# A change to a kernel

A Trainium2 kernel in Tile. Each change is traced through the code before it is run; then its result is given, and at the end why.

## The inputs

The reference program's inputs, by name, type and shape:

~~~text
x: float32 [8, 256, 1024]
itok_B_0_23: int32 [8]
itok_B_2_6: int32 [8]
itok_B_4_50: int32 [8]
itok_B_3_7: int32 [8]
L0_cond_W: float32 [1024, 1024]
L0_cond_b: float32 [1024]
L0_cond_lora_As: float32 [32, 1024, 16]
L0_cond_lora_Bs: float32 [32, 16, 1024]
L1_cond_W_gate: float32 [2752, 1024]
L1_cond_W_up: float32 [2752, 1024]
L1_cond_W_down: float32 [1024, 2752]
L1_cond_A_gate: float32 [1, 16, 16, 1024]
L1_cond_B_gate: float32 [1, 16, 2752, 16]
L1_cond_A_up: float32 [1, 16, 16, 1024]
L1_cond_B_up: float32 [1, 16, 2752, 16]
L1_cond_A_down: float32 [1, 16, 16, 2752]
L1_cond_B_down: float32 [1, 16, 1024, 16]
L2_cond_A: float32 [64, 1024, 16]
L2_cond_B: float32 [64, 16, 1024]
L3_cond_A: float32 [8, 1024, 16]
L3_cond_B: float32 [8, 16, 1024]
~~~

## The kernel

This version passes the check below. Parts that the changes do not touch are left out, as marked.

~~~python
from collections import defaultdict, deque
from contextlib import ExitStack
import concourse.bass as bass
import concourse.tile as tile
from concourse import mybir
from concourse._compat import with_exitstack
F32 = mybir.dt.float32
I32 = mybir.dt.int32
AF = mybir.ActivationFunctionType
ALU = mybir.AluOpType
P = 128
D = 1024
NC = D // P
HC = NC // 2
NB = 8
S = 256
R = 16
SLOTS1 = 16
SLOTS2 = 64
TB = 1024
BB = TB // S
NBLK = NB * S // TB
NN = TB // 512
F = 2752
FC = 21
FR = F - FC * P
GROUPS = ((0, 4), (4, 8), (8, 12), (12, 16), (16, 20), (20, 21))
REST = len(GROUPS) - 1
KQ = 4
PLACE = {1: 0, 2: 1, 5: 2, 6: 3, 7: 4, 3: 5, 4: 6}
SLOT = {1: 0, 3: 1, 2: 2, 5: 3, 6: 4, 7: 5, 4: 6}
ORDER = (1, 2, 3, 5, 6, 7, 4)
HPLACE = {1: 0, 2: 1, 3: 2, 5: 3, 6: 4, 7: 5, 4: 6}
WPLACE = {5: 0, 6: 1, 7: 2, 3: 3}
SHARE = {1: 1.1, 2: 0.8, 3: 1.1, 5: 0.7, 6: 0.3, 7: 0.3, 4: 0.8}
SHARE_REST = {1: 0.5, 2: 0.3, 3: 0.5, 5: 0.3, 6: 0.2, 7: 0.2, 4: 0.3}
BIG = 2048
NBIG = 22
@with_exitstack
def kernel_body(
    ctx: ExitStack,
    tc: tile.TileContext,
    xT: bass.AP,
    tok0: bass.AP,
    tok1: bass.AP,
    tok2: bass.AP,
    tok3: bass.AP,
    w0: bass.AP,
    b0: bass.AP,
    a0: bass.AP,
    bb0: bass.AP,
    wgu: list,
    wrem: bass.AP,
    wd2: bass.AP,
    wd: list,
    wrest: bass.AP,
    ag: bass.AP,
    au: bass.AP,
    ad: list,
    bgu: list,
    bd: bass.AP,
    a23: bass.AP,
    a2s: bass.AP,
    bb2: bass.AP,
    bb3: bass.AP,
    outT: bass.AP,
):
    nc = tc.nc
    const = ctx.enter_context(tc.tile_pool(name="const", bufs=1))
    upool = ctx.enter_context(tc.tile_pool(name="u", bufs=NBIG))
    apool = ctx.enter_context(tc.tile_pool(name="a", bufs=5))
    adpool = ctx.enter_context(tc.tile_pool(name="ad", bufs=2))
    bpool = ctx.enter_context(tc.tile_pool(name="b", bufs=1))
    bgpool = ctx.enter_context(tc.tile_pool(name="bg", bufs=2))
    tpool = ctx.enter_context(tc.tile_pool(name="t", bufs=2))
    dram = ctx.enter_context(tc.tile_pool(name="dram", bufs=1, space=bass.MemoryType.DRAM))
    ps_a = ctx.enter_context(tc.tile_pool(name="ps_a", bufs=2, space=bass.MemoryType.PSUM))
    ps_b = ctx.enter_context(tc.tile_pool(name="ps_b", bufs=1, space=bass.MemoryType.PSUM))
    ps_c = ctx.enter_context(tc.tile_pool(name="ps_c", bufs=1, space=bass.MemoryType.PSUM))
    ps_l = ctx.enter_context(tc.tile_pool(name="ps_l", bufs=4, space=bass.MemoryType.PSUM))
    def big(name):
        return upool.tile([P, BIG], F32, tag="u", name=name)
    def bank(pool, name):
        return pool.tile([P, 512], F32, tag=pool.name, name=name)
    ids = const.tile([P, 4, NB], I32, tag="ids", name="ids")
    for j, tok in enumerate((tok0, tok1, tok2, tok3)):
        nc.scalar.dma_start(out=ids[:, j, :], in_=tok[None, :].to_broadcast([P, NB]))
    part = const.tile([P, 1], I32, tag="part", name="part")
    nc.gpsimd.iota(part, pattern=[[0, 1]], base=0, channel_multiplier=1)
    part_f = const.tile([P, 1], F32, tag="part_f", name="part_f")
    nc.vector.tensor_copy(part_f, part)
    rank = const.tile([P, 1], I32, tag="rank", name="rank")
    nc.vector.tensor_single_scalar(rank, part, R - 1, op=ALU.bitwise_and)
    rank_f = const.tile([P, 1], F32, tag="rank_f", name="rank_f")
    nc.vector.tensor_copy(rank_f, rank)
    odd = const.tile([P, 1], I32, tag="odd", name="odd")
    nc.vector.tensor_single_scalar(odd, part, R, op=ALU.bitwise_and)
    odd_f = const.tile([P, 1], F32, tag="odd_f", name="odd_f")
    nc.vector.tensor_copy(odd_f, odd)
    nc.vector.tensor_scalar_mul(odd_f, odd_f, 1.0 / R)
    even_f = const.tile([P, 1], F32, tag="even_f", name="even_f")
    nc.vector.tensor_scalar(even_f, odd_f, -1.0, 1.0, op0=ALU.mult, op1=ALU.add)
    mask = const.tile([P, 512], F32, tag="mask", name="mask")
    nc.vector.memset(mask, 1.0)
    nc.vector.tensor_scalar_mul(mask[:, :S], mask[:, :S], even_f)
    nc.vector.tensor_scalar_mul(mask[:, S:], mask[:, S:], odd_f)
    off_a = const.tile([P, 4, NB], I32, tag="off_a", name="off_a")
    nc.vector.tensor_scalar(off_a, ids, float(P), part_f, op0=ALU.mult, op1=ALU.add)
    pairs = ids.rearrange("p l (k q) -> p l k q", q=2)
    sel = const.tile([P, 4, NBLK * NN], I32, tag="sel", name="sel")
    nc.vector.tensor_sub(sel, pairs[:, :, :, 1], pairs[:, :, :, 0])
    nc.vector.scalar_tensor_tensor(
        sel, sel, odd_f, pairs[:, :, :, 0], op0=ALU.mult, op1=ALU.add
    )
    off_b = const.tile([P, 4, NBLK], I32, tag="off_b", name="off_b")
    sel_v = sel.rearrange("p l (k n) -> p l k n", n=NN)
    for r in range(4):
        rows = slice(32 * r, 32 * r + 32)
        nc.vector.tensor_copy(off_b[rows], sel_v[rows, :, :, r // 2])
    nc.vector.tensor_scalar(off_b, off_b, float(R), rank_f, op0=ALU.mult, op1=ALU.add)
    off_d = const.tile([P, NBLK], I32, tag="off_d", name="off_d")
    for r in range(4):
        rows = slice(32 * r, 32 * r + 32)
        nc.vector.tensor_copy(off_d[rows], sel_v[rows, 1, :, r % 2])
    nc.vector.tensor_scalar(off_d, off_d, float(R), rank_f, op0=ALU.mult, op1=ALU.add)
    off_23 = const.tile([P, NBLK], I32, tag="off_23", name="off_23")
    for r in range(4):
        rows = slice(32 * r, 32 * r + 32)
        nc.vector.tensor_copy(off_23[rows], sel_v[rows, 2 + r % 2, :, r // 2])
    nc.vector.tensor_scalar(off_23, off_23, float(R), rank_f, op0=ALU.mult, op1=ALU.add)
    for r in (1, 3):
        rows = slice(32 * r, 32 * r + 32)
        nc.vector.tensor_single_scalar(off_23[rows], off_23[rows], float(SLOTS2 * R), op=ALU.add)
    bias = const.tile([P, NC], F32, tag="bias", name="bias")
    nc.scalar.dma_start(out=bias, in_=b0)
    quad_f = const.tile([P, 1], F32, tag="quad_f", name="quad_f")
    for r in range(4):
        nc.vector.memset(quad_f[32 * r : 32 * r + 32], float(r))
    row_f = const.tile([P, 1], F32, tag="row_f", name="row_f")
    nc.vector.scalar_tensor_tensor(
        row_f, rank_f, 4.0, quad_f, op0=ALU.mult, op1=ALU.add
    )
    off_gx = const.tile([P, NBLK, 2, NN], I32, tag="off_gx", name="off_gx")
    for g in range(2):
# ... lines 145 to 149 left out
    )
    def gather(t, table, off):
        nc.gpsimd.indirect_dma_start(
            out=t,
            out_offset=None,
            in_=table,
            in_offset=bass.IndirectOffsetOnAxis(ap=off, axis=0),
        )
    def gather_a(table, layer, blk, name, pool=apool, tag="a", width=NC * R):
        t = pool.tile([P, BB * width], F32, tag=tag, name=name)
        t = t[:, : BB * table.shape[1]].rearrange("p (b w) -> p b w", b=BB)
        for q in range(BB):
            b = blk * BB + q
            gather(t[:, q, :], table, off_a[:, layer, b : b + 1])
        return t
    def gather_b(table, off, name):
        t = bpool.tile([P, D], F32, tag="b", name=name)
        gather(t, table, off)
        return t
    def rank_out(ps, scale, name):
        t = tpool.tile([P, 512], F32, tag="t", name=name)
        nc.vector.scalar_tensor_tensor(t, ps, scale, mask, op0=ALU.mult, op1=ALU.mult)
        return t
    def shrink_into(ps, r, a, chunks, c, n, src, start, stop):
        v = a.rearrange("p b (r c) -> p (b r) c", c=chunks)[:, 2 * n * R : 2 * (n + 1) * R, c]
        nc.tensor.matmul(
            ps[32 * r : 32 * r + 32, :], v, src, start=start, stop=stop, skip_group_check=True
        )
    def shrink(a, src, scale, name):
        ps = bank(ps_l, name)
        for c in range(HC):
            for r in range(4):
                k = (r % 2) * HC + c
                shrink_into(ps, r, a, NC, k, r // 2, src[k][r // 2], c == 0, c == HC - 1)
        return rank_out(ps, scale, f"{name}_s")
    def expand(ps, b, i, t, lo, hi, start=False):
        nc.tensor.matmul(
            ps,
            b[lo:hi, i * P : (i + 1) * P],
            t[lo:hi, :],
            start=start,
            stop=True,
            skip_group_check=True,
        )
    def copy(dst, src, scale=1.0):
        nc.scalar.activation(dst, src, AF.Identity, scale=scale)
    units = []
    pending = []
    beside = deque()
    class Unit:
        def __init__(self, name, emit, share):
            self.name, self.emit, self.share = name, emit, share
            self.ahead = []
            units.append(self)
        def before(self, k, slot, f):
            self.ahead.append((k, slot, f))
        def at(self, slot, f):
            self.ahead.append((0, slot, f))
    ready = set()
    def queue(key, *items):
        beside.extend(items)
        beside.append((0, lambda: ready.add(key)))
    def need(key):
        while key not in ready:
            beside.popleft()[1]()
    def in_turn(*sums):
        items = []
        for i, (start, first, second) in enumerate(sums):
            if i == 0:
                items.append((0, start))
            items.append((1.4, first))
            if i + 1 < len(sums):
                items.append((0, sums[i + 1][0]))
            items.append((1.4, second))
        return items
# ... lines 225 to 227 left out
        def start():
            held.append(like(bank(ps_l, f"{name}_1")))
            copy(held[0], b12)
        def first():
            (p1,) = held
            sub(t3, b22, p1)
            sub(p1, p1, b11)
        def second():
            (p1,) = held
            p2 = like(bank(ps_l, f"{name}_2"))
            sub(p2, b22, p1)
            copy(t1, p1)
            copy(t2, p2)
            sub(t4, b21, p2)
        return start, first, second
    def flush():
        while pending:
            pending.pop(0)()
    def weight_sums(engine, a11, a12, a21, a22, s):
        w = a11.shape[-1]
        s2, s3, s4 = (s[:, j * w : (j + 1) * w] for j in range(3))
        engine.tensor_sub(s3, a11, a21)
        engine.tensor_add(a21, a21, a22)
        engine.tensor_sub(s2, a21, a11)
        engine.tensor_sub(s4, a12, s2)
        return {1: a11, 2: a12, 3: s4, 4: a22, 5: a21, 6: s2, 7: s3}
    def product(ps, w, moving, j, start=False):
        for k, (v, m) in enumerate(zip(w, moving)):
            nc.tensor.matmul(
                ps,
                v[j],
                m[j],
                start=start and k == 0,
                stop=k == len(moving) - 1,
                skip_group_check=True,
            )
    class Quads:
        deep = 2
        columns = (1, 0)
# ... lines 267 to 284 left out
        ENDS = {2: (0, 0, "E"), 6: (0, 1, "Z"), 7: (1, 1, "Y"), 4: (1, 0, "X")}
        KEY = {1: "B11", 2: "B21", 3: "B22", 5: "B12", 6: "B11", 7: "T3", 4: "B21"}
        def load(self, key):
            t = big(f"w_{self.name}_{key}")[:, : self.nq * 1024]
            self.raw[key] = t
            self.load_raw(key, t)
        def load_tok(self, s):
            i = ORDER[s]
            self.tok[i] = []
            for kk in range(2):
                need((self.blk, PLACE[i], kk))
                t = big(f"tk_{self.name}_{s}_{kk}")[:, : 7 * S]
                nc.sync.dma_start(out=t, in_=toks[self.blk][PLACE[i], kk])
                self.tok[i].append(t)
        def weights(self, i):
            return self.raw[self.KEY[i]].rearrange("p (q s m) -> p q s m", q=self.nq, s=4)
        def outer(self, out, a, b, op):
            if out not in self.raw:
                self.raw[out] = big(f"w_{self.name}_{out}")[:, : self.nq * 1024]
            f = nc.gpsimd.tensor_sub if op == "sub" else nc.gpsimd.tensor_add
            for q in range(self.nq):
                c = slice(q * 1024, (q + 1) * 1024)
                f(self.raw[out][:, c], self.raw[a][:, c], self.raw[b][:, c])
        def inner_sums(self, s):
            i = ORDER[s]
            w = self.weights(i)
            t = big(f"sw_{self.name}_{s}")[:, : self.nq * 1024]
            t = t.rearrange("p (s q m) -> p s q m", s=4, q=self.nq)
            m11, m12, m21, m22 = (w[:, :, j, :] for j in range(4))
            s1, s2, s3, s4 = (t[:, j] for j in range(4))
            nc.gpsimd.tensor_add(s1, m21, m22)
            nc.gpsimd.tensor_sub(s2, s1, m11)
            nc.gpsimd.tensor_sub(s3, m11, m21)
            nc.gpsimd.tensor_sub(s4, m12, s2)
            self.sums[i] = {1: m11, 2: m12, 3: s4, 4: m22, 5: s1, 6: s2, 7: s3}
        def result(self, key):
            t = big(f"c_{self.name}_{key}")[:, : self.nq * 1024]
            self.c[key] = t.rearrange("p (q i j t) -> p q i j t", q=self.nq, i=2, j=2)
        def operands(self, i):
            w, tok = self.sums.pop(i), self.tok.pop(i)
            return (
                lambda j, q, kk: w[j][:, q, kk * P : (kk + 1) * P],
                lambda j, kk: tok[kk][:, SLOT[j] * S : (SLOT[j] + 1) * S],
            )
        def step(self, s, at):
# ... lines 330 to 332 left out
            def half(pool, name):
                t = pool.tile([P, 512], F32, tag=pool.name, name=f"{name}_{n}")
                return t[:, : nq * S].rearrange("p (q t) -> p q t", q=nq)
            def block(ps, j, start=False):
                for q in range(nq):
                    for kk in range(self.deep):
                        nc.tensor.matmul(
                            ps[:, q, :],
                            w(j, q, kk),
                            tok(j, kk),
                            start=start and q == 0 and kk == 0,
                            stop=kk == self.deep - 1,
                            skip_group_check=True,
                        )
# ... lines 347 to 359 left out
            def view(c, r, k):
                return c[:, :, r, self.columns[k], :]
            def first(r, k, ps):
                if old is None:
                    copy(view(out, r, k), ps)
                else:
                    nc.vector.tensor_add(view(out, r, k), view(old, r, k), ps)
            def more(r, k, ps):
                nc.vector.tensor_add(view(out, r, k), view(out, r, k), ps)
                whole(r, k)
            also = {5: ("Z", "Y"), 6: ("Z", "X"), 7: ("Y", "X")}.get(i)
            def whole(r, k):
                if also:
                    a, b = (view(self.c[x], r, k) for x in also)
                    nc.vector.tensor_add(a, a, b)
# ... lines 375 to 398 left out
            def last():
                block(pa, 4)
                first(1, 0, pa)
                whole(1, 0)
                if i in self.ENDS:
                    n, table, key = self.ENDS[i]
                    self.done(n, table, self.c.pop(key))
            pending.append(last)
    class Down(Quads):
        deep = KQ
        columns = (0, 1)
        LIE = {1: (0, 0), 5: (0, 1), 6: (1, 0), 3: (1, 1), 2: (2, 0), 7: (2, 1)}
        def __init__(self, blk, name, done):
            self.blk, self.name, self.nq, self.done = blk, name, 2, done
            self.c, self.w, self.h, self.both = {}, {}, {}, {}
            self.units = []
            for s in range(len(ORDER)):
                u = Unit(f"{name}_{s}", lambda at, s=s: self.step(s, at), 0.7)
                u.before(2, 5, lambda s=s: self.load_first(s))
                u.before(1, 0, lambda s=s: self.load_second(s))
                u.before(1, 1, lambda s=s: self.sum_weights(s))
                u.before(1, 2, lambda s=s: self.sum_tokens(s))
                u.at(0, lambda s=s: need((self.name, s)))
                self.units.append(u)
        def source(self, i, k):
            c = slice(k * 1024, (k + 1) * 1024)
            if i in WPLACE:
                return wsum[WPLACE[i], :, c]
            return wd2[{1: 0, 2: 1, 4: 3}[i], :, c]
        def tiles(self, kind, s, count):
            return [
                big(f"{kind}{j}_{self.name}_{s}").rearrange("p (a c) -> p a c", a=2)
                for j in range(count)
            ]
        def load_first(self, s):
            i = ORDER[s]
            w, h = self.tiles("dw", s, 2), self.tiles("dh", s, 2)
            self.w[s], self.h[s] = w, h
            tok = hk[self.blk][HPLACE[i]]
            nc.sync.dma_start(out=w[0][:, 0], in_=self.source(i, 0))
            nc.sync.dma_start(out=w[0][:, 1], in_=self.source(i, 2))
            nc.sync.dma_start(out=h[0], in_=tok[:, 0:2])
            nc.sync.dma_start(out=h[1][:, 1], in_=tok[:, 3])
        def load_second(self, s):
            i = ORDER[s]
            self.w[s] += self.tiles("dx", s, 1)
            self.h[s] += self.tiles("dk", s, 1)
            both = self.both[s] = self.tiles("db", s, 1)[0]
            nc.sync.dma_start(out=both[:, 1], in_=self.source(i, 3))
            nc.sync.dma_start(out=self.w[s][2][:, 0], in_=self.source(i, 1))
            nc.sync.dma_start(out=self.h[s][2][:, 0], in_=hk[self.blk][HPLACE[i]][:, 2])
        def sum_weights(self, s):
            w = self.w[s]
            a11, a21, a12, a22 = w[0][:, 0], w[0][:, 1], w[2][:, 0], self.both[s][:, 1]
            s2, s4, s3 = w[1][:, 0], w[1][:, 1], w[2][:, 1]
            nc.gpsimd.tensor_sub(s3, a11, a21)
            nc.gpsimd.tensor_add(a21, a21, a22)
            nc.gpsimd.tensor_sub(s2, a21, a11)
            nc.gpsimd.tensor_sub(s4, a12, s2)
# ... lines 458 to 473 left out
            def place(tiles, j, a):
                if j == 4:
                    return both[:, a]
                t, b = self.LIE[j]
                return tiles[t][:, b]
            def weights(j, q, kk):
                return place(w, j, 1).rearrange("p (k q m) -> p k q m", k=KQ, q=2)[:, kk, q]
            def tokens(j, kk):
                return place(h, j, 0).rearrange("p (k t) -> p k t", k=KQ)[:, kk]
            return weights, tokens
    toks = [
        dram.tile([7, 2, P, 7 * S], F32, tag=f"toks{b}", name=f"toks{b}") for b in range(NBLK)
# ... lines 486 to 488 left out
        def add(cost, f):
            items.append((cost, f))
        def outer():
            for n in ("sa", "sb"):
                t[n] = big(f"{n}_{blk}_{kk}").rearrange("p (i c t) -> p i c t", i=2, c=2)
# ... lines 494 to 496 left out
            def start():
                for x in (a, b):
                    held.append(bank(ps_l, f"pq_{blk}_{kk}_{c}_{len(held)}"))
                    copy(held[-1], x[0])
            def first():
                p1, p2 = held
                nc.vector.tensor_sub(t["sb"][:, 0, c], p1, b[0])
                nc.vector.tensor_add(p2, p2, b[1])
            def second():
                p1, p2 = held
                copy(t["sa"][:, 0, c], p2)
                nc.vector.tensor_sub(p1, p2, a[0])
                copy(t["sa"][:, 1, c], p1)
                nc.vector.tensor_sub(t["sb"][:, 1, c], a[1], p1)
# ... lines 511 to 532 left out
            def store():
                nc.sync.dma_start(
                    out=toks[blk][place : place + count, kk, :, 3 * S :].rearrange("i p t -> p i t"),
                    in_=t[n, "t"].rearrange("p i s t -> p i (s t)"),
                )
                ready.update((blk, k, kk) for k in range(place, place + count))
# ... lines 539 to 552 left out
    x1d = [
        dram.tile([NN, 2, P, BIG], F32, tag=f"x1d{b}", name=f"x1d{b}") for b in range(NBLK)
    ]
    hd = [dram.tile([NN, P, BIG], F32, tag=f"hd{b}", name=f"hd{b}") for b in range(NBLK)]
    hk = [
        dram.tile([7, P, 4, KQ * S], F32, tag=f"hk{b}", name=f"hk{b}") for b in range(NBLK)
    ]
    wsum = dram.tile([4, P, 2 * BIG], F32, tag="wsum", name="wsum")
    def sum_down(c):
        t = big(f"wo_{c}").rearrange("p (j c) -> p j c", j=4)
        cols = slice(c * 512, (c + 1) * 512)
        nc.gpsimd.dma_start(out=t, in_=wd2[:, :, cols].rearrange("j p c -> p j c"))
        a11, a12, a21, a22 = (t[:, j] for j in range(4))
        nc.gpsimd.tensor_add(a22, a21, a22)
        nc.gpsimd.tensor_sub(a21, a11, a21)
        nc.gpsimd.tensor_sub(a11, a22, a11)
        nc.gpsimd.tensor_sub(a12, a12, a11)
        for j, x in enumerate((a22, a11, a21, a12)):
            nc.gpsimd.dma_start(out=wsum[j, :, cols], in_=x)
    sts = [{} for _ in range(NBLK)]
    arrival = [c + h for c in range(HC) for h in (0, HC)]
    def layer0(blk):
        st = sts[blk]
        def load_x():
            st["x"] = xs = [[None] * NN for _ in range(NC)]
            t = {}
            for n in range(NN):
                for h in range(2):
                    t[n, h] = big(f"x_{blk}_{n}_{h}").rearrange("p (c t) -> p c t", c=HC)
                for i, k in enumerate(arrival):
                    xs[k][n] = t[n, k // HC][:, k % HC, :]
                    at = blk * TB + n * 512
                    (nc.sync, nc.scalar)[i % 2 if blk == 0 else 0].dma_start(
                        out=xs[k][n], in_=xT[k * P : (k + 1) * P, at : at + 512]
                    )
            st["a0"] = gather_a(a0, 0, blk, f"a0_{blk}")
            st["b0"] = gather_b(bb0, off_b[:, 0, blk : blk + 1], f"b0_{blk}")
        def sum_x(c):
            xs = st["x"]
            t = big(f"xt_{blk}_{c}").rearrange("p (j t) -> p j t", j=4)
            b = xs[c] + xs[c + HC]
            t1, t2, t3, t4 = (t[:, j] for j in range(4))
            nc.vector.tensor_sub(t3, b[3], b[1])
            nc.vector.tensor_sub(t1, b[1], b[0])
            nc.vector.tensor_add(t2, t3, b[0])
            nc.vector.tensor_sub(t4, b[2], t2)
            st.setdefault("xm", {})[c] = {
                1: b[0], 2: b[2], 3: b[3], 4: t[:, 3], 5: t[:, 0], 6: t[:, 1], 7: t[:, 2]
            }
        def x1(k, n):
            key = "x1", n, k % 2
            if key not in st:
                st[key] = big(f"x1_{blk}_{n}_{k % 2}").rearrange(
                    "p (i c t) -> p i c t", i=2, c=2
                )
            return st[key][:, k // HC, (k // 2) % 2, :]
        def load_w(o):
            t = big(f"w0_{blk}_{o}").rearrange("p (j k) -> p j k", j=2)
            for j in range(2):
                nc.sync.dma_start(out=t[:, j], in_=w0[o + j * HC].rearrange("p c m -> p (c m)"))
            st["w", o] = t
        def sum_w(o):
            t = st["w", o]
            a = [t[:, j, h * 512 : (h + 1) * 512] for j in (0, 1) for h in (0, 1)]
            w = weight_sums(nc.vector, *a, big(f"sw0_{blk}_{o}"))
            st["ws", o] = [
                {j: x[:, c * P : (c + 1) * P] for j, x in w.items()} for c in range(HC)
            ]
        def first_shrink():
            st["t0"] = shrink(st["a0"], st["x"], 2.0, f"t0_{blk}")
        def with_bias(k, n, ps):
            nc.vector.scalar_tensor_tensor(
                x1(k, n), ps, bias[:, k : k + 1], st["x"][k][n], op0=ALU.add, op1=ALU.add
            )
        def more(k, n, ps):
            nc.vector.tensor_add(x1(k, n), x1(k, n), ps)
        def finished(kk):
            for n in range(NN):
                nc.sync.dma_start(
                    out=x1d[blk][n, kk], in_=st["x1", n, kk].rearrange("p i c t -> p (i c t)")
                )
            if blk == 0:
                beside.extend(prepare_tokens(blk, kk, [st["x1", n, kk] for n in range(NN)]))
        def plain(o, at):
            p, x = o + HC, st["x"]
            pss = {}
            at(0)
            for n in range(NN):
                for j in (o, p):
                    pss[j, n] = bank((ps_a, ps_l)[n], f"pp_{blk}_{j}_{n}")
                for i, c in enumerate(arrival):
                    for j in (o, p):
                        nc.tensor.matmul(
                            pss[j, n],
                            st["w", o][:, j // HC, c * P : (c + 1) * P],
                            x[c][n],
                            start=i == 0,
                            stop=i == NC - 1,
                        )
            first_shrink()
            for j in (o, p):
                for n in range(NN):
                    expand(pss[j, n], st["b0"], j, st["t0"], 64 * n, 64 * n + 64)
            for j in (o, p):
                for n in range(NN):
                    with_bias(j, n, pss[j, n])
            at(1)
            at(2)
            at(3)
            at(4)
        def job(o, at):
            p = o + HC
            w, moving = st["ws", o], [st["xm"][c] for c in range(HC)]
            n = f"0_{blk}_{o}"
            at(0)
            flush()
            pa, pc = bank(ps_a, f"pa_{n}"), bank(ps_c, f"pc_{n}")
            product(pa, w, moving, 1, True)
            with_bias(o, 0, pa)
            at(1)
            product(pc, w, moving, 5, True)
            with_bias(p, 1, pc)
            at(2)
# ... lines 676 to 682 left out
            at(5)
            pb = bank(ps_b, f"pb_{n}")
            product(pb, w, moving, 2, True)
            at(6)
            product(pa, w, moving, 4)
            pl = bank(ps_l, f"pl_{n}")
            b, t = st["b0"], st["t0"]
            expand(pb, b, o, t, 0, 64)
            expand(pc, b, o, t, 64, 128)
            expand(pa, b, p, t, 0, 64)
            expand(pl, b, p, t, 64, 128, start=True)
            more(o, 0, pb)
            more(o, 1, pc)
            with_bias(p, 0, pa)
            more(p, 1, pl)
            at(7)
        for i, o in enumerate((0, 2, 1, 3)):
            if blk == 0 and i == 0:
                u = Unit("0_plain", lambda at, o=o: plain(o, at), 0)
                u.before(1, 0, lambda o=o: load_w(o))
                u.before(1, 0, load_x)
                for c in range(HC):
                    u.before(1, 0, lambda c=c: sum_x(c))
            else:
                u = Unit(f"0_{blk}_{o}", lambda at, o=o: job(o, at), 1.3)
                u.before(1, 0, lambda o=o: load_w(o))
                u.before(1, 3, lambda o=o: sum_w(o))
                if i == 0:
                    u.before(1, 0, load_x)
                    for c in range(HC):
                        u.before(1, 4 + c // 2, lambda c=c: sum_x(c))
                    u.at(4, first_shrink)
            if i % 2:
                u.at(8, lambda kk=o % 2: finished(kk))
            if blk == 1 and i > 1:
                for c in ((0,), (1, 2))[i - 2]:
                    u.at((6, 0)[i - 2], lambda c=c: sum_down(c))
    def gate_up(blk):
        st = sts[blk]
        st["td"] = [
            const.tile([P, 512], F32, tag=f"td{n}", name=f"td_{blk}_{n}") for n in range(NN)
        ]
        def tables(g):
            b = bgpool.tile([P, 2, NN, P], F32, tag="bg", name=f"bgu_{blk}_{g}")
            for table in range(2):
                for n in range(NN):
                    gather(b[:, table, n], bgu[g], off_gx[:, blk, table, n : n + 1])
            st["bgu", g] = b
            chunks = ad[g].shape[1] // R
            st["ad", g] = (
                gather_a(ad[g], 1, blk, f"ad_{blk}_{g}", pool=adpool, tag="ad", width=4 * R),
                chunks,
            )
        def shrink_hidden(g, n, h):
            a, chunks = st["ad", g]
            ps = bank(ps_l, f"pd_{blk}_{g}_{n}")
            for r in range(len(h)):
                shrink_into(ps, r, a, chunks, r, n, h[r], True, True)
            rows, td = slice(0, 32 * len(h)), st["td"][n]
            if g == REST:
                nc.vector.memset(td, 0.0)
            nc.vector.tensor_add(td[rows], td[rows], ps[rows])
        def expand_gu(table, n, g, r, ps, cols=slice(0, P), outs=slice(0, P)):
            rows = slice(32 * r, 32 * r + 32)
            nc.tensor.matmul(
                ps[outs],
                st["bgu", g][rows, table, n, cols],
                st["t"][rows, table, n, :],
                start=True,
                stop=True,
                skip_group_check=True,
            )
        def job(g):
            held = {}
            def raw(key, t):
                nc.sync.dma_start(out=t, in_=wgu[g][int(key[1]) - 1, int(key[2]) - 1])
# ... lines 759 to 761 left out
                def lora():
                    for r in range(4):
                        lo[r] = bank(ps_l, f"pl_{blk}_{g}_{n}_{table}_{r}")
                        expand_gu(table, n, g, r, lo[r])
# ... lines 766 to 768 left out
                def each(f, *get):
                    for r in range(4):
                        beside.append((0.69, lambda r=r: f(*(x(r) for x in get))))
                def at(t):
                    return lambda r: t[:, r]
                def bank_of(r):
                    return lo[r]
# ... lines 776 to 789 left out
                    def send(place, t, kh):
                        nc.sync.dma_start(
                            out=hk[blk][place, :, :, g * S : (g + 1) * S],
                            in_=t[:, 2 * kh : 2 * kh + 2].rearrange("p r (j t) -> p (r j) t", j=2),
                        )
                    def store():
                        if g == KQ:
                            nc.sync.dma_start(
                                out=hd[blk][n], in_=u.rearrange("p r t -> p (r t)")
                            )
                            return
                        held["h", n] = u
                        for kh in (0, 1) if n == 0 else (1,):
                            send(n + kh, u, kh)
# ... lines 804 to 819 left out
                    def send_sums():
                        send(HPLACE[7], u, 0)
                        send(HPLACE[5], u, 1)
                        send(HPLACE[6], held["h", 0], 0)
                        send(HPLACE[4], held["h", 0], 1)
# ... lines 825 to 833 left out
            def raw(key, t):
                kh, table = int(key[1]) - 1, int(key[2]) - 1
                if table == 0:
                    nc.sync.dma_start(out=t, in_=wrem[kh, 0])
                    return
                nc.sync.dma_start(out=t[:, :512], in_=wrem[kh, 1, :, :512])
                w = t[:, 512:].rearrange("p (c m) -> p c m", m=P)
                for j in range(2):
                    a = st["agu"][j].rearrange("p b (r c) -> p c (b r)", c=NC)
                    nc.scalar.copy(
                        w[:, :, j * BB * R : (j + 1) * BB * R], a[:, kh * HC : (kh + 1) * HC, :]
                    )
# ... lines 846 to 856 left out
                def spread(j):
                    src = slice(64 * j + 32 * n, 64 * j + 32 * n + 32)
                    ps = bank(ps_l, f"pt_{blk}_{n}_{j}")
                    for r in range(4):
                        copy(ps[32 * r : 32 * r + 32], u[src, 1, :], 0.5)
                    nc.vector.tensor_mul(t[:, j, n, :], ps, mask)
                for j in range(2):
                    beside.append((0.69, lambda j=j: spread(j)))
                def lora():
                    for j in range(3):
                        lo.append(bank(ps_l, f"plr_{blk}_{n}_{j}"))
                    expand_gu(0, n, REST, 0, lo[0])
                    expand_gu(1, n, REST, 0, lo[1])
                    for j in range(2):
                        half = slice(FR * j, FR * j + FR)
                        expand_gu(j, n, REST, 1, lo[2], slice(0, FR), half)
                def gates():
                    nc.scalar.activation(lo[0], g[:, 0], AF.Sigmoid)
                    nc.scalar.activation(lo[2][:FR], g[:FR, 1], AF.Sigmoid)
                    copy(u[:FR, 1], g[FR:, 1])
                left = slice(0, FR)
                def hidden():
                    nc.vector.memset(hr[FR:, 1, n], 0.0)
                    shrink_hidden(REST, n, [hr[:, 0, n], hr[:, 1, n]])
                def multiply(to, x, y):
                    beside.append((0.69, lambda: nc.vector.tensor_mul(to(), x(), y())))
# ... lines 883 to 893 left out
            def shrink_tables():
                st["agu"] = [
                    gather_a(t, 1, blk, f"agu_{blk}_{j}") for j, t in enumerate((ag, au))
                ]
# ... lines 898 to 902 left out
    def down_projection(blk):
        st = sts[blk]
        st["x2"] = [[None] * NN for _ in range(NC)]
        x2 = st["x2"]
# ... lines 907 to 918 left out
            def add(k):
                nc.vector.tensor_add(c[:, k], c[:, k], x1[:, k % 2, k // 2])
            queue(("x2", blk, mh, n), *((0.69, lambda k=k: add(k)) for k in range(HC)))
        two = Down(blk, f"d_{blk}", done)
        def load_h():
            st["h"] = []
            for n in range(NN):
                t = big(f"h_{blk}_{n}")
                nc.sync.dma_start(out=t, in_=hd[blk][n])
                st["h"].append(t.rearrange("p (r t) -> p r t", r=4))
# ... lines 929 to 946 left out
        def rank_rows():
            for n in range(NN):
                rows = slice(64 + 32 * n, 96 + 32 * n)
                t = big(f"rr_{blk}_{n}").rearrange("p (r t) -> p r t", r=4)[rows]
                for r in range(4):
                    copy(t[:, r], st["td"][n][32 * r : 32 * r + 32], 0.5)
                nc.vector.tensor_add(t[:, 0:2], t[:, 0:2], t[:, 2:4])
                nc.vector.tensor_add(t[:, 0], t[:, 0], t[:, 1])
                nc.vector.tensor_mul(st["hr"][rows, 1, n], t[:, 0], mask[rows])
        def load_w(o, g):
            if g == REST and o % 2:
                t = st["w", o - 1, g][:, 1024:]
            else:
                t = big(f"wd_{blk}_{g}_{o}")
            k = 1 if g == REST else 2
            nc.sync.dma_start(
                out=t[:, : (2 if g == REST else 4) * k * P],
                in_=wd[g - KQ][o].rearrange("p c m -> p (c m)"),
            )
            if g == REST and o == 0:
                wr = st["wr"] = big(f"wr_{blk}")[:, :D]
                gather(wr, bd, off_d[:, blk : blk + 1])
                nc.sync.dma_start(out=wr[:FR], in_=wrest)
            st["w", o, g] = t
        def sum_w(o, g):
            t, p = st["w", o, g], o + HC
            k = 1 if g == REST else 2
            if g == REST:
                wr = st["wr"]
                a = t[:, :P], wr[:, o * P : (o + 1) * P], t[:, P : 2 * P], wr[:, p * P : (p + 1) * P]
            else:
                a = [t[:, j * 2 * P : (j + 1) * 2 * P] for j in range(4)]
            w = weight_sums(nc.gpsimd, *a, t[:, 4 * k * P :])
            st.setdefault(("wt", o), []).extend(
                {j: x[:, c * P : (c + 1) * P] for j, x in w.items()} for c in range(k)
            )
        def job(o, at):
# ... lines 984 to 986 left out
            def more(k, j, ps):
                nc.vector.tensor_add(x2[k][j], x2[k][j], ps)
            at(0)
            pa, pc = bank(ps_a, f"pa_{n}"), bank(ps_c, f"pc_{n}")
            product(pa, w, moving, 1, True)
            more(o, 0, pa)
            at(1)
            product(pc, w, moving, 5, True)
            more(p, 1, pc)
            at(2)
# ... lines 997 to 1003 left out
            at(5)
            pb = bank(ps_b, f"pb_{n}")
            product(pb, w, moving, 2, True)
            more(o, 0, pb)
            at(6)
# ... lines 1009 to 1011 left out
            def last():
                product(pa, w, moving, 4)
                more(p, 0, pa)
            pending.append(last)
        def tables23():
            st["a23"] = gather_b(a23, off_23[:, blk : blk + 1], f"a23_{blk}")
            st["b2"] = gather_a(bb2, 2, blk, f"bb2_{blk}")
            st["b3"] = gather_a(bb3, 3, blk, f"bb3_{blk}")
            a_s = gather_a(a2s, 2, blk, f"a2s_{blk}")
            v, w = (x.rearrange("p b (r c) -> p (b r) c", c=NC) for x in (a_s, st["b3"]))
            ps = bank(ps_l, f"pba_{blk}")
            for c in range(NC):
                for n in range(NN):
                    both = slice(2 * n * R, 2 * (n + 1) * R)
                    nc.tensor.matmul(
                        ps[64 * n : 64 * n + 32, : 2 * R],
                        v[:, both, c],
                        w[:, both, c],
                        start=c == 0,
                        stop=c == NC - 1,
                    )
            ba = st["ba"] = const.tile([P, P], F32, tag="ba", name=f"ba_{blk}")
            nc.gpsimd.memset(ba, 0.0)
            for n in range(NN):
                rows, at = slice(64 * n, 64 * n + 32), 64 * n + 32
                nc.vector.tensor_scalar_mul(ba[rows, at : at + R], ps[rows, :R], even_f[rows])
                nc.vector.tensor_scalar_mul(
                    ba[rows, at + R : at + 2 * R], ps[rows, R : 2 * R], odd_f[rows]
                )
        def shrink23(chunks):
            for mh in range(2):
                for n in range(NN):
                    need(("x2", blk, mh, n))
            if chunks[0] == 0:
                st["p23"] = bank(ps_l, f"p23_{blk}")
            for c in chunks:
                for r in range(4):
                    shrink_into(
                        st["p23"],
                        r,
                        (st["b2"], st["b3"])[r % 2],
                        NC,
                        c,
                        r // 2,
                        st["x2"][c][r // 2],
                        c == 0,
                        c == NC - 1,
                    )
        def last_layers():
            flush()
            x2 = st["x2"]
            shrink23([HC - 1, NC - 1])
            ps = st["p23"]
            t = rank_out(ps, 1.0, f"t2_{blk}")
            nc.tensor.matmul(ps, st["ba"], t, start=False, stop=True, skip_group_check=True)
            t = rank_out(ps, 1.0, f"t23_{blk}")
            for o in range(NC):
                pss = [bank((ps_l, ps_a)[o % 2], f"p23_{blk}_{o}_{n}") for n in range(NN)]
                for n in range(NN):
                    expand(pss[n], st["a23"], o, t, 64 * n, 64 * n + 64, start=True)
                for n in range(NN):
                    nc.vector.tensor_add(x2[o][n], x2[o][n], pss[n])
                    at = blk * TB + n * 512
                    def store(o=o, n=n, at=at):
                        nc.scalar.dma_start(
                            out=outT[o * P : (o + 1) * P, at : at + 512], in_=x2[o][n]
                        )
                    if blk + 1 < NBLK:
                        beside.append((0.2, store))
                    else:
                        store()
        def next_tokens(kk):
            h = []
            for n in range(NN):
                t = big(f"xn_{blk}_{n}_{kk}")
                nc.sync.dma_start(out=t, in_=x1d[blk + 1][n, kk])
                h.append(t.rearrange("p (i c t) -> p i c t", i=2, c=2))
            beside.extend(prepare_tokens(blk + 1, kk, h))
        if blk + 1 < NBLK:
            for kk in range(2):
                two.units[1 + 2 * kk].at(0, lambda kk=kk: next_tokens(kk))
        for o in range(HC):
            u = Unit(f"2_{blk}_{o}", lambda at, o=o: job(o, at), 1.2)
            for g in (KQ, REST):
                u.before(2, 0, lambda o=o, g=g: load_w(o, g))
                u.before(1, 3, lambda o=o, g=g: sum_w(o, g))
            if o == 0:
                u.before(3, 4, rank_rows)
                u.before(2, 0, load_h)
                u.before(1, 4, sum_h)
                u.at(0, lambda: need(("hm", blk)))
                u.before(2, 5, tables23)
            else:
                u.at(5, lambda o=o: shrink23([o - 1, o - 1 + HC]))
        units[-1].at(9, last_layers)
    for blk in range(NBLK):
        layer0(blk)
    for blk in range(NBLK):
        gate_up(blk)
        down_projection(blk)
    hooks = defaultdict(list)
    for i, u in enumerate(units):
        for k, slot, f in u.ahead:
            hooks[(i - k, slot) if i >= k else (-1, 0)].append(f)
    for f in hooks[-1, 0]:
        f()
    for i, u in enumerate(units):
        def at(slot):
            for f in hooks.pop((i, slot), ()):
                f()
            spent = 0
            while beside and spent < u.share:
                cost, f = beside.popleft()
                f()
                spent += cost
        u.emit(at)
        for slot in sorted(s for j, s in list(hooks) if j == i):
            for f in hooks.pop((i, slot), ()):
                f()
    flush()
def _weight(np, w_t):
    k, m = w_t.shape
    return np.ascontiguousarray(w_t.reshape(k // P, P, m // P, P).transpose(2, 1, 0, 3))
def _shrink(np, a):
    s, k, r = a.shape
    return np.ascontiguousarray(
        a.reshape(s, k // P, P, r).transpose(0, 2, 3, 1).reshape(s * P, k // P * r)
    )
def _groups():
    out = [(f0 * P, f1 * P) for f0, f1 in GROUPS]
    out[-1] = (out[-1][0], F)
    return out
def kernel(**inputs):
# ... lines 1145 to 1147 left out
    given = {k: np.asarray(v) for k, v in inputs.items()}
    def expands(a):
        return np.ascontiguousarray(a.reshape(-1, a.shape[-1]))
    g = given
# ... lines 1152 to 1155 left out
    def expand_gu(f0, f1):
        t = np.stack([x[:, :, f0:f1] for x in (bg, bu)])
        t = np.pad(t, ((0, 0), (0, 0), (0, 0), (0, 4 * P - (f1 - f0))))
        return np.ascontiguousarray(t.reshape(-1, P))
    def quads(tables, q):
        w = np.stack(tables).reshape(2, 2, 2, 2, P, q, 2, P)
        w = w.transpose(1, 0, 4, 5, 6, 2, 3, 7)
        return np.ascontiguousarray(w.reshape(2, 2, P, -1))
    def shrink_down(lo, hi):
        a = a_down[:, lo:hi]
        return _shrink(np, np.pad(a, ((0, 0), (0, -(hi - lo) % P), (0, 0))))
    def pairs(f0, f1):
        w = _weight(np, down[f0 * P : f1 * P])
        w = np.stack([w[:HC], w[HC:]], 1)
        w = w.transpose(0, 2, 1, 3, 4)
        return np.ascontiguousarray(w.reshape(HC, P, -1, P))
    whole = FC * P
    last = slice(whole - P, whole)
    down2 = down[: KQ * 4 * P].reshape(KQ, 2, 2, P, 2, 2, 2, P)
    down2 = down2.transpose(4, 1, 3, 6, 2, 0, 5, 7)
    g_rest = np.concatenate([gate[:, last], gate[:, whole:], up[:, whole:]], 1)
    u_rest = np.concatenate([up[:, last], np.zeros((D, P), up.dtype)], 1)
    arrays = {
        "xT": np.ascontiguousarray(g["x"].reshape(NB * S, D).T),
        "tok0": g["itok_B_0_23"],
        "tok1": g["itok_B_2_6"],
        "tok2": g["itok_B_4_50"],
        "tok3": g["itok_B_3_7"],
        "w0": _weight(np, g["L0_cond_W"].T),
        "b0": np.ascontiguousarray(g["L0_cond_b"].reshape(NC, P).T),
        "a0": _shrink(np, g["L0_cond_lora_As"]),
        "bb0": expands(g["L0_cond_lora_Bs"]),
        "wgu": [
            quads([gate[:, f0 * P : f1 * P], up[:, f0 * P : f1 * P]], 2) for f0, f1 in GROUPS[:-1]
# ... lines 1190 to 1194 left out
        "ag": _shrink(np, g["L1_cond_A_gate"][0].transpose(0, 2, 1)),
        "au": _shrink(np, g["L1_cond_A_up"][0].transpose(0, 2, 1)),
        "ad": [shrink_down(lo, hi) for lo, hi in _groups()],
        "bgu": [expand_gu(lo, hi) for lo, hi in _groups()],
        "bd": expands(g["L1_cond_B_down"][0].transpose(0, 2, 1)),
        "a23": np.concatenate([expands(g[f"L{i}_cond_A"].transpose(0, 2, 1)) for i in (2, 3)]),
        "a2s": _shrink(np, g["L2_cond_A"]),
        "bb2": _shrink(np, g["L2_cond_B"].transpose(0, 2, 1)),
        "bb3": _shrink(np, g["L3_cond_B"].transpose(0, 2, 1)),
    }
    nc = bacc.Bacc("TRN2", target_bir_lowering=False, num_devices=1)
    sent, args = {}, {}
    def declare(name, a):
        sent[name] = np.ascontiguousarray(a)
        return nc.dram_tensor(
            name, a.shape, mybir.dt.from_np(a.dtype), kind="ExternalInput"
        ).ap()
    for name, a in arrays.items():
        if isinstance(a, list):
            args[name] = [declare(f"in_{name}_{i}_dram", part) for i, part in enumerate(a)]
        else:
            args[name] = declare(f"in_{name}_dram", a)
    args["outT"] = nc.dram_tensor("out_0_dram", (D, NB * S), F32, kind="ExternalOutput").ap()
# ... lines 1218 to 1220 left out
    got = r.results[0]["out_0_dram"]
    return np.ascontiguousarray(got.T).reshape(NB, S, D)
~~~

## The check

Each version is built for the chip and then run in the instruction-level simulator with its race detector on. The run must end, and the outputs must be finite and agree with the reference within bounds. A version can fail by a data race, a semaphore race, a deadlock, NaN or inf, wrong values, a read of memory that it has not written, or a refusal by the build. The simulator fills memory that was never written with NaN and refuses most reads of bytes that still belong to an earlier tile. Tile gives a tile its slot at its first write; tiles of one tag take their slots in the order in which the code first writes them, while other ready work may be reordered; a deadlock over slots is found when the kernel is built. The race detector takes semaphore waits and drains, with what follows from them, as order. Queue order serves between TensorE's matmuls and transposes, except in the row-tile case below; on another engine it does not order a compute instruction's write after an earlier compute instruction's read, whatever the distance. It also counts as data races, when nothing orders them, two engines on one PSUM bank and 32-partition quadrant, reads included; two matmuls from different row tiles of one tiling mode into one bank and quadrant; and two Pool instructions in which different Q7 cores both read or both write the same 16 partitions, the cores being counted from each operand's start partition. A wait on an engine's compute instruction covers its earlier compute instructions. Most reads of SBUF or PSUM bytes last written under another tensor's name are refused, padding included.

## Change 1, to the kernel above

~~~diff
--- before.py
+++ after.py
@@ -34,6 +34,8 @@
 WPLACE = {5: 0, 6: 1, 7: 2, 3: 3}
 SHARE = {1: 1.1, 2: 0.8, 3: 1.1, 5: 0.7, 6: 0.3, 7: 0.3, 4: 0.8}
 SHARE_REST = {1: 0.5, 2: 0.3, 3: 0.5, 5: 0.3, 6: 0.2, 7: 0.2, 4: 0.3}
+TAIL = (0, 2, 4, 6)
+WARM = 3
 BIG = 2048
 NBIG = 22
 @with_exitstack
@@ -63,6 +65,7 @@
     a2s: bass.AP,
     bb2: bass.AP,
     bb3: bass.AP,
+    b23: bass.AP,
     outT: bass.AP,
 ):
     nc = tc.nc
@@ -82,9 +85,12 @@
         return upool.tile([P, BIG], F32, tag="u", name=name)
     def bank(pool, name):
         return pool.tile([P, 512], F32, tag=pool.name, name=name)
+    zero = big("zero")[:, :512]
+    nc.vector.memset(zero, 0.0)
+    ps_zero = bank(ps_b, "ps_zero")
     ids = const.tile([P, 4, NB], I32, tag="ids", name="ids")
     for j, tok in enumerate((tok0, tok1, tok2, tok3)):
-        nc.scalar.dma_start(out=ids[:, j, :], in_=tok[None, :].to_broadcast([P, NB]))
+        nc.gpsimd.dma_start(out=ids[:, j, :], in_=tok[None, :].to_broadcast([P, NB]))
     part = const.tile([P, 1], I32, tag="part", name="part")
     nc.gpsimd.iota(part, pattern=[[0, 1]], base=0, channel_multiplier=1)
     part_f = const.tile([P, 1], F32, tag="part_f", name="part_f")
@@ -132,7 +138,7 @@
         rows = slice(32 * r, 32 * r + 32)
         nc.vector.tensor_single_scalar(off_23[rows], off_23[rows], float(SLOTS2 * R), op=ALU.add)
     bias = const.tile([P, NC], F32, tag="bias", name="bias")
-    nc.scalar.dma_start(out=bias, in_=b0)
+    nc.gpsimd.dma_start(out=bias, in_=b0)
     quad_f = const.tile([P, 1], F32, tag="quad_f", name="quad_f")
     for r in range(4):
         nc.vector.memset(quad_f[32 * r : 32 * r + 32], float(r))
@@ -582,9 +588,10 @@
                 for i, k in enumerate(arrival):
                     xs[k][n] = t[n, k // HC][:, k % HC, :]
                     at = blk * TB + n * 512
-                    (nc.sync, nc.scalar)[i % 2 if blk == 0 else 0].dma_start(
-                        out=xs[k][n], in_=xT[k * P : (k + 1) * P, at : at + 512]
-                    )
+                    q = (nc.sync, nc.scalar)[i % 2 if blk == 0 else 0]
+                    if blk == 0 and n == 0 and i < 4:
+                        load_piece(q, k)
+                    q.dma_start(out=xs[k][n], in_=xT[k * P : (k + 1) * P, at : at + 512])
             st["a0"] = gather_a(a0, 0, blk, f"a0_{blk}")
             st["b0"] = gather_b(bb0, off_b[:, 0, blk : blk + 1], f"b0_{blk}")
         def sum_x(c):
@@ -606,6 +613,16 @@
                     "p (i c t) -> p i c t", i=2, c=2
                 )
             return st[key][:, k // HC, (k // 2) % 2, :]
+        def load_piece(q, k):
+            if ("w", 0) not in st:
+                st["w", 0] = big(f"w0_{blk}_0").rearrange("p (j k) -> p j k", j=2)
+            c = slice(k, k + 1 if k % HC == 0 else k + HC - 1)
+            q.dma_start(
+                out=st["w", 0][:, :, c.start * P : c.stop * P].rearrange(
+                    "p j (c m) -> p j c m", m=P
+                ),
+                in_=w0[0 : HC + 1 : HC, :, c, :].rearrange("j p c m -> p j c m"),
+            )
         def load_w(o):
             t = big(f"w0_{blk}_{o}").rearrange("p (j k) -> p j k", j=2)
             for j in range(2):
@@ -637,6 +654,8 @@
             p, x = o + HC, st["x"]
             pss = {}
             at(0)
+            for _ in range(WARM):
+                nc.tensor.matmul(ps_zero, zero[:, :P], zero, start=True, stop=True)
             for n in range(NN):
                 for j in (o, p):
                     pss[j, n] = bank((ps_a, ps_l)[n], f"pp_{blk}_{j}_{n}")
@@ -699,7 +718,6 @@
         for i, o in enumerate((0, 2, 1, 3)):
             if blk == 0 and i == 0:
                 u = Unit("0_plain", lambda at, o=o: plain(o, at), 0)
-                u.before(1, 0, lambda o=o: load_w(o))
                 u.before(1, 0, load_x)
                 for c in range(HC):
                     u.before(1, 0, lambda c=c: sum_x(c))
@@ -1018,6 +1036,8 @@
             st["b2"] = gather_a(bb2, 2, blk, f"bb2_{blk}")
             st["b3"] = gather_a(bb3, 3, blk, f"bb3_{blk}")
             a_s = gather_a(a2s, 2, blk, f"a2s_{blk}")
+            rows_b = big(f"b23_{blk}")[:, :D]
+            gather(rows_b, b23, off_23[:, blk : blk + 1])
             v, w = (x.rearrange("p b (r c) -> p (b r) c", c=NC) for x in (a_s, st["b3"]))
             ps = bank(ps_l, f"pba_{blk}")
             for c in range(NC):
@@ -1030,14 +1050,29 @@
                         start=c == 0,
                         stop=c == NC - 1,
                     )
-            ba = st["ba"] = const.tile([P, P], F32, tag="ba", name=f"ba_{blk}")
-            nc.gpsimd.memset(ba, 0.0)
+            ba = const.tile([P, 2 * R], F32, tag="ba", name=f"ba_{blk}")
             for n in range(NN):
-                rows, at = slice(64 * n, 64 * n + 32), 64 * n + 32
-                nc.vector.tensor_scalar_mul(ba[rows, at : at + R], ps[rows, :R], even_f[rows])
-                nc.vector.tensor_scalar_mul(
-                    ba[rows, at + R : at + 2 * R], ps[rows, R : 2 * R], odd_f[rows]
-                )
+                rows = slice(64 * n, 64 * n + 32)
+                nc.vector.tensor_scalar_mul(ba[rows, :R], ps[rows, :R], even_f[rows])
+                nc.vector.tensor_scalar_mul(ba[rows, R:], ps[rows, R : 2 * R], odd_f[rows])
+            st["b3_rows"] = rows_b, ba
+        def table3():
+            rows_b, ba = st.pop("b3_rows")
+            ps = bank(ps_l, f"pbb_{blk}")
+            v = ps.rearrange("p (n r c) -> p n r c", n=NN, c=NC)
+            for c in range(NC):
+                for n in range(NN):
+                    rows = slice(64 * n, 64 * n + 32)
+                    nc.tensor.matmul(
+                        v[:, n, :, c],
+                        rows_b[rows, c * P : (c + 1) * P],
+                        ba[rows],
+                        start=True,
+                        stop=True,
+                        skip_group_check=True,
+                    )
+            b3 = st["b3"].rearrange("p b w -> p (b w)")
+            nc.vector.tensor_add(b3, b3, ps)
         def shrink23(chunks):
             for mh in range(2):
                 for n in range(NN):
@@ -1062,15 +1097,19 @@
             x2 = st["x2"]
             shrink23([HC - 1, NC - 1])
             ps = st["p23"]
-            t = rank_out(ps, 1.0, f"t2_{blk}")
-            nc.tensor.matmul(ps, st["ba"], t, start=False, stop=True, skip_group_check=True)
             t = rank_out(ps, 1.0, f"t23_{blk}")
+            if blk + 1 == NBLK:
+                spare = big("spare").rearrange("p (j t) -> p j t", j=4)
             for o in range(NC):
                 pss = [bank((ps_l, ps_a)[o % 2], f"p23_{blk}_{o}_{n}") for n in range(NN)]
                 for n in range(NN):
                     expand(pss[n], st["a23"], o, t, 64 * n, 64 * n + 64, start=True)
                 for n in range(NN):
-                    nc.vector.tensor_add(x2[o][n], x2[o][n], pss[n])
+                    if blk + 1 == NBLK and o in TAIL and n == 1:
+                        copy(spare[:, TAIL.index(o)], pss[n])
+                        nc.gpsimd.tensor_add(x2[o][n], x2[o][n], spare[:, TAIL.index(o)])
+                    else:
+                        nc.vector.tensor_add(x2[o][n], x2[o][n], pss[n])
                     at = blk * TB + n * 512
                     def store(o=o, n=n, at=at):
                         nc.scalar.dma_start(
@@ -1101,6 +1140,7 @@
                 u.before(1, 4, sum_h)
                 u.at(0, lambda: need(("hm", blk)))
                 u.before(2, 5, tables23)
+                u.before(1, 5, table3)
             else:
                 u.at(5, lambda o=o: shrink23([o - 1, o - 1 + HC]))
         units[-1].at(9, last_layers)
@@ -1201,6 +1241,7 @@
         "a2s": _shrink(np, g["L2_cond_A"]),
         "bb2": _shrink(np, g["L2_cond_B"].transpose(0, 2, 1)),
         "bb3": _shrink(np, g["L3_cond_B"].transpose(0, 2, 1)),
+        "b23": np.concatenate([expands(g[f"L{i}_cond_B"]) for i in (2, 3)]),
     }
     nc = bacc.Bacc("TRN2", target_bir_lowering=False, num_devices=1)
     sent, args = {}, {}
~~~

### Trace

1. Hunks in order.
- `TAIL`, `WARM`, and the argument `b23`.
- `zero` (tag "u", memset on VectorE) and `ps_zero` (tag ps_b).
- The `ids` and `bias` DMAs move to the GpSimd queue.
- `load_piece` fills `st["w", 0]` in four DMAs; `load_w(0)` is dropped for `0_plain`.
- Three warm matmuls into `ps_zero`.
- `rows_b` (tag "u", [128, 1024]) is gathered from `b23` with `off_23`.
- `ba` shrinks to [128, 32] with no memset.
- New `table3`: 16 matmuls into one ps_l bank, then `b3 += ps`.
- `last_layers` drops `t2` and the `ba` matmul; it adds `spare` and Pool adds.
- Hook `table3` at `before(1, 5)`; host array `b23`.

2. `zero` and the warm matmuls. `memset(zero, 0.0)` writes all of `[:, :512]` before the reads of `zero[:, :P]` and `zero`. The output is [128, 512] fp32, one bank, full array. `ps_zero` is first written in `plain`, and its last access is the third warm matmul. The first `pb` comes in `job` of a later unit, so the single ps_b slot is free by then. `zero` holds one "u" slot during `0_plain`: zero, four x tiles, w0 and four xt tiles make 10. The next unit's `load_w` and `sum_w` add two, and the x1 tiles a few more, which stays below 22.

3. `ids` and `bias` on GpSimd. Source and destination dtypes match and no PSUM is involved. The DMA page allows a source that repeats. The readers `off_a`, `sel` and `with_bias` wait on these tiles through Tile's semaphores.

4. `load_piece`. `arrival` = [0, 4, 1, 5, 2, 6, 3, 7], and `i < 4` gives k = 0, 4, 1, 5.
- k=0: `slice(0,1)`.
- k=4: `slice(4,5)`.
- k=1: `slice(1,4)`.
- k=5: `slice(5,8)`.
Chunks 0 to 7 are each covered once. `w0[0:5:4]` selects o = 0 and 4, which equals `o + j*HC` for o=0. The destination is [p, 2, c, 128], matching "p j c m". `plain` reads `st["w", 0][:, j // HC, c*P:(c+1)*P]`, all written. The function is defined before the hooks run, so the name resolves.

5. `rows_b`. `expands(L_B)` flattens to rows slot·16+r, the same layout as `a23`, provided B has D as its last axis. `bb3` is `_shrink(B.transpose(0,2,1))` with shape (s, k=D, r), so B is (s, r, D). Each row has 1024 elements. `off_23` quadrant r holds layer `2 + r % 2` and pair `r // 2`. Rows 0-31 are therefore layer 2 for n=0, and rows 64-95 are layer 2 for n=1. The gather writes all 128 partitions.

6. `ba`. The two VectorE lines write `ba[rows, :16]` and `ba[rows, 16:]` for rows 0-31 and 64-95. `table3` reads only `ba[rows]` for the same rows, so losing the memset leaves no unwritten read. The `ps` region read is `[rows, :32]`, written by the `pba` matmuls.

7. Algebra of the fold. The old code added `ba.T @ t2` onto the layer-3 rows of `p23`, with t2 = masked B2·x. The new code forms `rows_b[rows, chunk].T @ ba[rows]`, which gives [128 d, 32 (b r)], and adds it into `b3`. The layout of `b3` is "p (b r c)" with b=4, r=16, c=8, which is 512 columns. In `v` ("p (n r c)", n=2, c=8, r=32) the column is n·256 + r·8 + c, with r = (b%2)·16 + rank. The layouts match. The parity masks in `ba` keep the two sequences of a pair apart. The hook lands at unit i−1, slot 5, after `tables23` (i−2, slot 5) and before the first `shrink23` (o=1, slot 5). The mathematics holds.

8. `start=True` on all 16 matmuls of one bank. Each clears the written-bits of the bank but not the data, as the Trainium skill's "PSUM — Partial Sum Buffer" states. Each matmul writes its own 32 strided columns once and nothing accumulates. Over c=0..7 and n=0..1 all 512 columns on 128 partitions are written, so `tensor_add(b3, b3, ps)` reads written data with one PSUM input.

9. Row tiles in `table3`. Do two row tiles write one bank and quadrant?
- c=0, n=0: operands `rows_b[0:32, 0:128]` and `ba[0:32]`, K=32, start partition 0, row tile 0. Output `v[:, 0, :, 0]` is partitions 0-127, columns 0, 8, …, 248.
- c=0, n=1: operands at partitions 64-95, row tile 64, same K=32 and M=128 mode. Output `v[:, 1, :, 0]` is partitions 0-127, columns 256, …, 504 of the same tile `ps`.
- c=3 and c=7 alternate the same way.
The tile is [128, 512] fp32, exactly one bank, and both matmuls cover all four quadrants. The Trainium skill's PSUM page says different row tiles cannot access the same bank at the same time, that software must synchronise them, and that disjoint columns still collide. The addresses are disjoint, so no data dependency lies between n=0 and n=1. Tile gives two TensorE instructions queue order only, and the check does not accept queue order across row tiles. Could a wait on an operand cover it? Those waits are on VectorE (`ba`) and on the gather's DMA; neither follows from a `table3` matmul. Nothing orders the pair, on any schedule.

10. Comparison with existing multi-row-tile sites, as a test of step 9. `expand_gu` uses rows 32r and takes a new bank `lo[r]` per r. In `lora` of the rest group, `lo[2]` gets both matmuls with r=1, one row tile. `expand` in `last_layers` uses one bank per n. The `pba` matmuls have K=128 and differ only in column tile. None of these sites puts two row tiles of one mode into one bank and quadrant, whereas `table3` does.

11. `spare` and the Pool adds. For o = 0, 2, 4, 6 and n=1, ScalarE copies `pss[1]` into `spare[:, 0..3]`, each written before its read. The GpSimd operands are `x2[o][1]` and `spare`, both SBUF. `spare` starts at partition 0. The definition of `x2[o][n]` is in `done`, which is left out. VectorE reads `pss[0]` while ScalarE reads `pss[1]`, and these are different live tiles in different banks. This code runs in the last block only, after `table3` of block 0.

12. Slots. `rows_b` holds a "u" slot from unit i−2 to unit i−1, during the last Down units, and `spare` takes one at the end. `pbb` takes a ps_l slot and frees it at the add. The live "u" count depends on `step`, `operands`, `done` and `sum_h`, which are left out, so the total cannot be formed. SBUF use falls slightly, since `ba` shrinks. Whether the builder accepts a PSUM output with step 8 the Trainium skill does not say, beyond describing strided outputs as slow and as setting bits only on their columns.

13. Weighing. A slot deadlock or a build refusal would be met first, but neither follows from the printed lines. The unordered pair in `table3` (row tiles 0 and 64 into bank `pbb_0`) is certain on every schedule and is met in block 0. The forecast is a data race reported as a PSUM bank conflict.

Verdict before the run: it fails with a data race (chance of passing: 6 in 100).

### Result

The version failed with a data race.

~~~text
PsumBankConflict: PSUM bank conflict (core 0): PE WRITE(pbb_0_4805) and the earlier PE WRITE(pbb_0_4805) both use PSUM bank 5, partitions 0-31, and nothing orders them: the earlier instruction is PE instruction #1890 and engine PE is only synchronized with PE instructions through #1865. PSUM collision: two Tensor Engine matmuls from different row tiles (stationary operands at SBUF partitions 0 and 64, tiling mode 32x128) write the same PSUM bank quadrant (partitions 0-127 and 0-127) without ordering. The PE array runs different row tiles of one tiling mode concurrently; on trn2 this is NRT error 1004 (PSUM_COLLISION) at 4 or more fp32 columns per matmul and silently wrong sums at 1-2 columns.
Prior Instruction I-4806 :  PE Matmult wait:S[DMASW0_49]>=320 out=[dt.float32@pbb_0_4805_set:[[512, 128], [8, 32]]] in=[dt.float32@ba_0_4701_set:[[32, 32], [1, 32]], dt.float32@b23_0_4680_set:[[2048, 32], [1, 128]]] start_tensor_calc=True stop_tensor_calc=True tile_size=(32, 128) tile_position=(0, 0) 
Current Instruction I-4807 :  PE Matmult out=[dt.float32@pbb_0_4805_set+256:[[512, 128], [8, 32]]] in=[dt.float32@ba_0_4701_set+2048:[[32, 32], [1, 32]], dt.float32@b23_0_4680_set+131072:[[2048, 32], [1, 128]]] start_tensor_calc=True stop_tensor_calc=True tile_size=(32, 128) tile_position=(64, 0) 
~~~

## Trying a fix

Step 9 found this fault. I-4806 (`rows_b[0:32]`, tile_position (0, 0)) and I-4807 (`rows_b[64:96]`, tile_position (64, 0), output +256) both write `pbb_0_4805` in bank 5. A repair must give each `n`, hence each row tile, its own PSUM tile.

~~~diff
--- before.py
+++ after.py
@@ -1059,11 +1059,14 @@
         def table3():
             rows_b, ba = st.pop("b3_rows")
-            ps = bank(ps_l, f"pbb_{blk}")
-            v = ps.rearrange("p (n r c) -> p n r c", n=NN, c=NC)
-            for c in range(NC):
-                for n in range(NN):
-                    rows = slice(64 * n, 64 * n + 32)
+            b3 = st["b3"].rearrange("p b w -> p (b w)")
+            width = 2 * R * NC
+            for n in range(NN):
+                rows = slice(64 * n, 64 * n + 32)
+                cols = slice(n * width, (n + 1) * width)
+                ps = bank(ps_l, f"pbb_{blk}_{n}")[:, :width]
+                v = ps.rearrange("p (r c) -> p r c", c=NC)
+                for c in range(NC):
                     nc.tensor.matmul(
-                        v[:, n, :, c],
+                        v[:, :, c],
                         rows_b[rows, c * P : (c + 1) * P],
                         ba[rows],
@@ -1072,6 +1075,5 @@
                         skip_group_check=True,
                     )
-            b3 = st["b3"].rearrange("p b w -> p (b w)")
-            nc.vector.tensor_add(b3, b3, ps)
+                nc.vector.tensor_add(b3[:, cols], b3[:, cols], ps)
         def shrink23(chunks):
             for mh in range(2):
~~~

Each PSUM tile now receives eight matmuls of one row tile. If the second takes the first's slot, its writes wait for the `tensor_add` that read the first. Columns 0 to 255 are all written, and each half lands at `n * 256` in `b3`. The new risk is one more `ps_l` allocation, mild because the first tile is freed by its own add. Faults after block 0's `table3`, such as in `spare` or the left-out `done`, may still be hidden. Chance of passing: 86 in 100.

The patched version passed the check.

The pass confirms the fold, the step-8 writes and, in the simulator, the split; it was not run on a chip. The patch cures the fault and adds no wait on TensorE beyond slot reuse, but with `n` outermost it gives up the alternation of the two row tiles. "A repair must give each `n`" its own tile is too strong: a wait between the row tiles would also do. The printed code shows no other place to mend.

## Why change 1 failed

The rule that decides the case is in the message and in the Trainium skill's "PSUM — Partial Sum Buffer": matmuls from different row tiles of one tiling mode may not write one bank and quadrant unordered, even at disjoint columns. Before the change, the `ba` matmul contracted all 128 partitions, so it had no second row tile. The fault would be met on a chip too: each `table3` matmul writes 32 fp32 columns, and both sources give error 1004 at 4 or more.

The trace in hindsight. Step 9 decided it, and named the pair that the message prints.

The failing run settles two doubts of step 12: the build accepted the PSUM output with step 8 and found no slot deadlock. The race ended that run before the values were compared. The patched version keeps the strided writes of step 8 and the fold of step 7, and its pass bears both out. Steps 11 and 12 met left-out lines (`done`, `step`, `operands`, `sum_h`) and said so; the verdict did not rest on them.

To carry over. When a new loop issues matmuls with fewer than 128 contraction rows from different start partitions, list each one's PSUM bank and quadrants. Two row tiles of one tiling mode need separate banks, separate quadrants, or a wait or an explicit drain between them; disjoint columns and queue order do not suffice.
